# A change to a kernel

A Trainium2 kernel in raw Bass. Each change is traced through the code before it is run; then its result is given, and at the end why.

## The inputs

From the reference program:

~~~python
kernel_name = 'mk_flamingo_gated_d4_seqx_r8_74ab02'
~~~

The reference program's inputs, by name, type and shape:

~~~text
x: float32 [32, 128, 128]
ctx_2048: float32 [32, 128, 256]
itok_Bx1_68_817: int32 [32, 1]
mask_BxS2_fk1: float32 [32, 128]
mask_BxS2_if0: int32 [32, 128]
g_xattn: float32 [4]
g_ffn: float32 [4]
L0_xattn_W_src: float32 [256, 256]
L0_xattn_b_src: float32 [256]
L0_xattn_W_tgt: float32 [128, 128]
L0_xattn_b_tgt: float32 [128]
L0_xattn_W_out: float32 [128, 256]
L0_xattn_b_out: float32 [128]
L0_ffn_W_gate: float32 [128, 8]
L0_ffn_b_gate: float32 [8]
L0_ffn_W1: float32 [8, 128, 128]
L0_ffn_b1: float32 [8, 128]
L0_ffn_W2: float32 [8, 128, 128]
L0_ffn_b2: float32 [8, 128]
L1_xattn_W_in: float32 [128, 128]
L1_xattn_b_in: float32 [128]
L1_xattn_g_res: float32 [128]
L1_xattn_g_init: float32 [256]
L1_ffn_router_w: float32 [128, 16]
L1_ffn_wg_r: float32 [16, 128, 32]
L1_ffn_wu_r: float32 [16, 128, 32]
L1_ffn_wd_r: float32 [16, 32, 128]
L1_ffn_wg_s: float32 [2, 128, 64]
L1_ffn_wu_s: float32 [2, 128, 64]
L1_ffn_wd_s: float32 [2, 64, 128]
L2_xattn_Wq: float32 [128, 1024]
L2_xattn_Wkv: float32 [256, 2048]
L2_xattn_null_kv: float32 [2, 64]
L2_xattn_Wout: float32 [1024, 128]
L2_xattn_ln_scale: float32 [128]
L2_xattn_ln_bias: float32 [128]
L2_ffn_attention_mask: float32 [4, 1, 512, 512]
L2_ffn_position_ids: int32 [4, 512]
L2_ffn_router_w: float32 [128, 1]
L2_ffn_router_b: float32 [1]
L2_ffn_wq: float32 [128, 128]
L2_ffn_wk: float32 [128, 128]
L2_ffn_wv: float32 [128, 128]
L2_ffn_wo: float32 [128, 128]
L2_ffn_w1: float32 [128, 512]
L2_ffn_w2: float32 [512, 128]
L2_ffn_ln1: float32 [128]
L2_ffn_ln2: float32 [128]
L3_xattn_b: float32 [128]
L3_ffn_W_exp: float32 [128, 512]
L3_ffn_b_exp: float32 [512]
L3_ffn_up_weights: float32 [9, 256, 2, 2]
L3_ffn_up_bias: float32 [512]
L3_ffn_down_weights: float32 [9, 256, 2, 2]
L3_ffn_W_con: float32 [512, 128]
L3_ffn_b_con: float32 [128]
L3_ffn_down_bias: float32 [128]
~~~

## The kernel

This version passes the check below. Parts that the changes do not touch are left out, as marked.

~~~python
from contextlib import ExitStack
import concourse.bass as bass
from concourse import mybir
F32 = mybir.dt.float32
BF16 = mybir.dt.bfloat16
I32 = mybir.dt.int32
U32 = mybir.dt.uint32
ALU = mybir.AluOpType
ACT = mybir.ActivationFunctionType
AX = mybir.AxisListType
P = 128
NB = 32
D = 128
DC = 256
G4 = 4
TURNS4 = NB // G4
TURNS2 = NB // 2
EPS_LN = 1e-5
# ... lines 19 to 24 left out
def done(n):
    return n + BASE
def bc(ap, shape):
    return ap.broadcast_to(shape)
def setup_block(nc, K, A):
    with ExitStack() as c:
        def sb(name, shape, dt=F32):
            return c.enter_context(nc.sbuf_tensor(name, shape, dt))
        def sem(name):
            return c.enter_context(nc.semaphore(name))
# ... lines 35 to 73 left out
            def _(act):
                K.load_weights(act, 0)
                act.wait_ge(small_loaded, 96)
                nc.scalar.activation(K.tg[:, :], gates[:, :], ACT.Tanh).then_inc(K.gates_ready, 1)
# ... lines 78 to 116 left out
            def _(pe):
                pe.wait_ge(lens_ready, 1)
                nc.tensor.matmul(K.J[:, 0, 0:NB], upto[:, :], lens[:, :], start=True, stop=True).then_inc(counted, 1)
                pe.wait_ge(ends_hot_ready, 1)
                for b in range(NB):
                    m = nc.tensor.matmul(K.J[:, 1, b:b + 1], ends_hot[:, b, :], K.ones_bf[:, 0:1], start=True, stop=True)
                m.then_inc(counted, 1)
                pe.wait_ge(marks_ready, 1)
                nc.tensor.matmul(K.J[:, 0, 0:NB], upto[:, :], ends[:, :], start=True, stop=True).then_inc(counted, 1)
# ... lines 126 to 141 left out
    def __init__(self, nc, c, tag, groups, seqs, first, extra, psum_steps, shared=()):
# ... lines 143 to 159 left out
        def sem(name):
            return c.enter_context(nc.semaphore(f"{tag}_{name}"))
        self.scores_ready = sem("scores_ready")
        self.max_ready = sem("max_ready")
        self.shifted = sem("shifted")
# ... lines 165 to 172 left out
        self.ln_chain = sem("ln_chain")
        self.rstd_ready = sem("rstd_ready")
        self.centred_ready = sem("centred_ready")
        self.xn_ready = sem("xn_ready")
        self.wait_carried = sem("wait_carried")
        self.x_done = sem("x_done")
# ... lines 179 to 185 left out
        for ahead, step in sched:
# ... lines 187 to 191 left out
        for ahead, step in sched:
# ... lines 193 to 214 left out
        return done((2 if kind in self.shared else 1) * n)
def start_counts(engine, sems):
    for s in sems:
        engine.sem_inc(s, BASE)
# ... lines 219 to 221 left out
    def sb(name, shape, dt=F32):
        return c.enter_context(nc.sbuf_tensor(f"{tag}_{name}", shape, dt))
# ... lines 224 to 238 left out
        m = nc.tensor.transpose(K.T[:, s, h * P:(h + 1) * P], B.exp[:, s, h, :], K.w["ident"][:, :])
# ... lines 240 to 249 left out
def dve_shift(nc, K, v, a, B, it, k, g, scale, clamp=False):
# ... lines 251 to 261 left out
def act_exp(nc, K, act, a, B, it, k, g, scale, null=False):
# ... lines 263 to 289 left out
def pool_rstd(nc, K, pool, ln_chain, rstd_ready):
    pool.wait_ge(ln_chain, 7)
    for own in (slice(0, G4), slice(G4, NB)):
        nc.gpsimd.tensor_tensor(K.rstd[:, own], K.var[:, own], K.neg_half[:, own], ALU.pow).then_inc(rstd_ready, 1)
def pool_normalise(nc, K, pool, a, xn, turn, k):
    b = a.seqs * turn + k
    own = bass.ds(b, 1)
# ... lines 297 to 313 left out
        def sb(name, shape, dt=F32):
            return c.enter_context(nc.sbuf_tensor(f"l0_{name}", shape, dt))
        def sem(name):
            return c.enter_context(nc.semaphore(f"l0_{name}"))
# ... lines 318 to 324 left out
        xn = sb("xn", [P, 2, D])
        xnT = sb("xnT", [P, 5, P])
# ... lines 327 to 344 left out
        bias_summed = sem("bias_summed")
        bias_ready = sem("bias_ready")
        ln_chain = sem("ln_chain")
        rstd_ready = sem("rstd_ready")
        xn_ready = sem("xn_ready")
# ... lines 350 to 360 left out
        shifted = sem("shifted")
# ... lines 362 to 373 left out
        x_done = sem("x_done")
# ... lines 375 to 434 left out
                def turn(b):
                    pe.wait_ge(exp_ready, b + 1)
                    need(pe, turned_copied, b)
                    for h in range(H):
                        m = nc.tensor.transpose(K.T[:, h // 4, (h % 4) * P:(h % 4 + 1) * P], exp[:, b % 2, h, :], ident[:, :])
                    m.then_inc(turned, 1)
# ... lines 441 to 449 left out
                def turn_sums(b):
                    pe.wait_ge(sums_copied, b + 1)
                    for g in range(2):
                        m = nc.tensor.transpose(K.O[:, b % 2, 2 * P + g * P:2 * P + (g + 1) * P], sums[:, g, :], ident[:, :])
                    m.then_inc(sums_turned, 1)
# ... lines 455 to 532 left out
                def statistics(b):
                    v.wait_ge(x_done, b + 1)
                    nc.vector.bn_stats(K.st6[:, b, :], K.x[:, b, :])
# ... lines 536 to 572 left out
                def copy_sums(b):
                    act.wait_ge(summed, b + 1)
                    nc.scalar.copy(sums[:, :, :], K.O[:, b % 2, 0:2 * P].rearrange("p (g t) -> p g t", g=2)).then_inc(sums_copied, 1)
# ... lines 576 to 610 left out
                def residual(b):
                    need(pool, x_done, b - 1)
                    nc.gpsimd.tensor_tensor(xb[:, b % 2, :], K.x[:, b, :], gate_bias[:, :], ALU.add).then_inc(xb_ready, 1)
# ... lines 614 to 629 left out
def run_turns(engine, turn):
    with engine.Fori(0, TURNS4 // 2 - 1) as pair:
        turn(2 * pair, 0, False)
        turn(2 * pair + 1, 1, False)
    turn(TURNS4 - 2, 0, False)
    turn(TURNS4 - 1, 1, True)
def normalise4(nc, K, v, it, xn, xn_ready, used):
    v.wait_ge(used, done(it))
    for j in range(G4):
        b = 4 * it + j
        n = nc.vector.tensor_scalar(xn[:, j, :], K.x[:, b, :], K.mean[:, bass.ds(b, 1)], K.rstd[:, bass.ds(b, 1)],
                                    ALU.subtract, ALU.mult)
    n.then_inc(xn_ready, 1)
# ... lines 643 to 659 left out
    shape = [P, 2, experts]
# ... lines 661 to 675 left out
def middle_layers(nc, K, A):
# ... lines 677 to 680 left out
    CH = 5
    T = TURNS4
    N = CH * T
# ... lines 684 to 688 left out
    with ExitStack() as c:
        def sb(name, shape, dt=F32):
            return c.enter_context(nc.sbuf_tensor(f"m_{name}", shape, dt))
        def sem(name):
            return c.enter_context(nc.semaphore(f"m_{name}"))
        xn = sb("xn", [P, G4, D])
        xnT = sb("xnT", [P, 3, G4 * P])
# ... lines 696 to 701 left out
        hidden = sb("hidden", [P, 4, G4 * P])
        ln_chain = sem("ln_chain")
        rstd_ready = sem("rstd_ready")
        prepared = sem("prepared")
        xn_ready = sem("xn_ready")
        xn_turned = sem("xn_turned")
        xnT_ready = sem("xnT_ready")
# ... lines 709 to 721 left out
        h_ready = sem("h_ready")
        relu_ready = sem("relu_ready")
        weighed = sem("weighed")
        y_ready = sem("y_ready")
        x_done = sem("x_done")
# ... lines 727 to 799 left out
        shifted = sem("shifted")
# ... lines 801 to 832 left out
        with nc.Block() as block:
# ... lines 834 to 923 left out
            def _(pe):
                ident = K.w["ident"]
                pe.wait_ge(K.w_loaded[1], K.w_count[1])
                def rows(t):
                    pe.wait_ge(xn_ready, t + 1)
                    need(pe, xnT_ready, t)
                    need(pe, dep_ready, t - 2)
                    for j in range(G4):
                        m = nc.tensor.transpose(K.T[:, 0, j * P:(j + 1) * P], xn[:, j, :], ident[:, :])
                    m.then_inc(xn_turned, 1)
# ... lines 934 to 988 left out
                def first(t, e):
                    n = E * t + e
                    need(pe, relu_ready, n - 2)
                    nc.tensor.matmul(h_banks[n % 3], K.w["w1_0"][:, e, :], xnT[:, t % 3, :], start=True, stop=True).then_inc(h_ready, 1)
                def second(t, e):
                    n = E * t + e
                    pe.wait_ge(weighed, n + 1)
                    for j in range(G4):
                        m = nc.tensor.matmul(K.O[:, t % 2, j * P:(j + 1) * P], hidden[:, n % 4, j * P:(j + 1) * P],
                                             K.w["w2_0"][:, e, :], start=False, stop=(e == E - 1 and j == G4 - 1), skip_group_check=True)
                    m.then_inc(y_ready, 1)
# ... lines 1000 to 1041 left out
                def down(n):
# ... lines 1043 to 1052 left out
                    for j in range(G4):
                        m = nc.tensor.matmul(K.T[:, t % 2, j * P:(j + 1) * P], hidden1[:, n % 4, j * P:(j + 1) * P],
                                             K.w["wd1"][:, ch, :], start=(ch == 0 and j == 0), stop=(ch == CH - 1 and j == G4 - 1),
                                             skip_group_check=True)
# ... lines 1057 to 1121 left out
            def _(act):
                def copy_rows(t):
                    act.wait_ge(xn_turned, t + 1)
                    nc.scalar.copy(xnT[:, t % 3, :], K.T[:, 0, :]).then_inc(xnT_ready, 1)
# ... lines 1126 to 1228 left out
            def _(v):
# ... lines 1230 to 1278 left out
                def finish(t):
                    v.wait_ge(y_ready, E * (t + 1))
                    xs = K.x[:, turn_of(t), :]
# ... lines 1282 to 1315 left out
                    nc.vector.tensor_tensor(hot[:, :, :], bc(K.w["ident"][:, :].unsqueeze(1), [P, G4, P]),
                                            bc(K.plug[:, turn_of(t)].unsqueeze(2), [P, G4, P]), ALU.mult).then_inc(hot_ready, 1)
# ... lines 1318 to 1405 left out
                def finish1(t):
                    v.wait_ge(y1_ready, CH * (t + 1))
                    xs = K.x[:, turn_of(t), :]
                    nc.vector.scalar_tensor_tensor(out=xs, in0=by_seq(K.T[:, t % 2, :]), scalar=half_gate[:, 0:1], in1=xs,
                                                   op0=ALU.mult, op1=ALU.add).then_inc(x1_done, 1)
                def statistics(t):
                    v.wait_ge(x1_done, t + 1)
                    v.wait_ge(mid_moments_ready, t + 1)
                    for j in range(G4):
                        nc.vector.bn_stats(K.st6[:, G4 * t + j, :], K.x[:, G4 * t + j, :])
# ... lines 1416 to 1518 left out
def layer2_attention(nc, K, A):
    H, HD, NT = 16, 64, 8
    UNITS = 2 * NB
    HALF = NT // 2
    scale = float(HD) ** -0.5
    with ExitStack() as c:
        def sb(name, shape, dt=F32):
            return c.enter_context(nc.sbuf_tensor(f"l2_{name}", shape, dt))
        def sem(name):
            return c.enter_context(nc.semaphore(f"l2_{name}"))
        ctxT = sb("ctxT", [P, 4, 2, P])
        xn = sb("xn", [P, 2, D])
        xnT = sb("xnT", [P, 2, P])
# ... lines 1532 to 1555 left out
        prepared = sem("prepared")
        ln_chain = sem("ln_chain")
        rstd_ready = sem("rstd_ready")
        xn_ready = sem("xn_ready")
# ... lines 1560 to 1570 left out
        shifted = sem("shifted")
# ... lines 1572 to 1584 left out
        x_done = sem("x_done")
# ... lines 1586 to 1592 left out
        with nc.Block() as block:
# ... lines 1594 to 1612 left out
            def _(pe):
                pe.wait_ge(K.w_loaded[4], K.w_count[4])
                ident = K.w["ident"]
# ... lines 1616 to 1664 left out
                def turn(b, i):
                    u = 2 * b + i
                    pe.wait_ge(weighed, u + 1)
                    need(pe, turned_copied, u)
                    for n in range(NT):
                        m = nc.tensor.transpose(K.T[:, n // HALF, (n % HALF) * P:(n % HALF + 1) * P], exp[:, u % 2, n, 0:P], ident[:, :])
                    m.then_inc(turned, 1)
# ... lines 1672 to 1850 left out
            def _(act):
# ... lines 1852 to 1854 left out
                def copy_keys(b, i):
                    act.wait_ge(k_ready, 2 * b + i + 1)
                    nc.scalar.activation(kT[:, b % 2, HALF * i:HALF * i + HALF, :], tiles(K.J[:, i, :]), ACT.Identity,
                                         bias=neg_nullk[:, 0:1]).then_inc(k_copied, 1)
# ... lines 1859 to 1871 left out
                def copy_attended(b, i):
                    act.wait_ge(summed, 2 * b + i + 1)
                    nc.scalar.activation(attnT[:, b % 2, HALF * i:HALF * i + HALF, :], tiles(K.O[:, i, :]), ACT.Identity,
                                         bias=K.w["nullv"][:, 0:1]).then_inc(attn_copied, 1)
# ... lines 1876 to 1902 left out
            def _(pool):
# ... lines 1904 to 1908 left out
                def normalise(b):
                    pool.wait_ge(rstd_ready, 1 if b < G4 else 2)
                    need(pool, x_turned, b - 1)
                    nc.gpsimd.tensor_scalar(xn[:, b % 2, :], K.x[:, b, :], K.mean[:, b:b + 1], K.rstd[:, b:b + 1],
                                            ALU.subtract, ALU.mult).then_inc(xn_ready, 1)
# ... lines 1914 to 1919 left out
                def out_rstd(b):
# ... lines 1921 to 1923 left out
                    nc.gpsimd.tensor_tensor(orstd[:, k:k + 1], ovar[:, k:k + 1], K.neg_half[:, 0:1], ALU.pow).then_inc(orstd_ready, 1)
                def residual(b):
                    need(pool, x_done, b - 1)
                    nc.gpsimd.tensor_tensor(xb[:, b % 2, :], K.x[:, b, :], gbias[:, :], ALU.add).then_inc(xb_ready, 1)
                def router_scale(t):
                    own = slice(G4 * t, G4 * t + G4)
                    pool.wait_ge(router_var, t + 1)
                    nc.gpsimd.tensor_tensor(K.rstd[:, own], K.var[:, own], K.neg_half[:, own], ALU.pow).then_inc(router_rstd, 1)
                def router_rows(k):
                    pool.wait_ge(router_rstd, k // G4 + 1)
                    nc.gpsimd.tensor_scalar(K.ctx[:, k, 0:D], K.x[:, k, :], K.moments[:, k, 0:1], K.rstd[:, k:k + 1],
                                            ALU.subtract, ALU.mult).then_inc(router_xn, 1)
# ... lines 1936 to 1963 left out
def layer2_ffn(nc, K, A):
# ... lines 1965 to 1967 left out
    F = 512
    CH = F // P
    RC = 9
    XT = D + RC
    LAST = NB - G4
# ... lines 1973 to 1975 left out
    with ExitStack() as c:
        def sb(name, shape, dt=F32):
            return c.enter_context(nc.sbuf_tensor(f"f2_{name}", shape, dt))
        def sem(name):
            return c.enter_context(nc.semaphore(f"f2_{name}"))
# ... lines 1981 to 2035 left out
        h_ready = sem("h_ready")
        gelu_ready = sem("gelu_ready")
        x_done = sem("x_done")
        xs, tabs = xt[:, :, 0:D], xt[:, :, D:XT]
# ... lines 2040 to 2044 left out
        with nc.Block() as block:
            @block.sync
            def _(sp):
                sp.dma_start(pos_i[:, :], A["posT"]).then_inc(loaded, 16)
                sp.dma_start(maskr[:, :, :], A["L2_ffn_attention_mask"].rearrange("b o q k -> q (b o) k")[0:P, :, 0:P])\
                    .then_inc(loaded, 16)
                for r in range(4):
                    for i in range(3):
                        row = 32 * r + i
                        sp.dma_start(K.kbias_rows[row:row + 1, :].rearrange("o (b k) -> o b k", b=NB), K.part32[:, i, :])\
                            .then_inc(K.kbias_moved, 16)
                sp.wait_ge(loaded, 32)
            @block.tensor
            def _(pe):
                ident = K.w["ident"]
# ... lines 2060 to 2063 left out
                nc.tensor.transpose(K.S[0:NB, 0, 0:P], wr[:, :], ident[:, :]).then_inc(event["router_turned"], 1)
# ... lines 2065 to 2088 left out
                m.then_inc(event["rows_turned"], 1)
# ... lines 2090 to 2094 left out
                pe.wait_ge(event["folded"], 1)
# ... lines 2096 to 2167 left out
                for ch in range(CH):
                    pe.wait_ge(gelu_ready, done(ch - 1))
                    nc.tensor.matmul(K.S[:, ch % 2, :], w1[:, ch * P:(ch + 1) * P], xsT[:, :], start=True, stop=True)\
                        .then_inc(h_ready, 1)
                pe.wait_ge(gelu_ready, done(CH))
# ... lines 2173 to 2189 left out
            def _(act):
# ... lines 2191 to 2200 left out
                nc.scalar.copy(half2[:, :, :, :].rearrange("p a b s -> p a (b s)"), K.O[:, :, :]).then_inc(event["half_kept"], 1)
                act.wait_ge(event["rows_turned"], 1)
                nc.scalar.copy(xsT[:, :], K.S[:, 0, :]).then_inc(event["xsT"], 1)
# ... lines 2204 to 2222 left out
                for half in range(2):
                    own = slice(2 * half, 2 * half + 2)
                    act.wait_ge(event["shifted"], half + 1)
# ... lines 2226 to 2235 left out
                nc.scalar.copy(xsT[:, :], K.O[:, 0, :]).then_inc(event["x1nT"], 1)
                for ch in range(CH):
                    act.wait_ge(h_ready, done(ch + 1))
                    nc.scalar.activation(hT[:, ch, :], K.S[:, ch % 2, :], ACT.Gelu_apprx_tanh).then_inc(gelu_ready, 1)
            @block.gpsimd
            def _(pool):
                own = slice(LAST, NB)
                nc.gpsimd.memset(sel2[:, :, :, :], 0.0).then_inc(event["cleared"], 1)
                nc.gpsimd.memset(qT2[:, :, :], 0.0).then_inc(event["cleared"], 1)
                nc.gpsimd.memset(pad[:, :], 0.0).then_inc(event["cleared"], 1)
                pool.wait_ge(event["variances"], 1)
                nc.gpsimd.tensor_tensor(K.rstd[:, own], K.var[:, own], K.neg_half[:, own], ALU.pow).then_inc(event["rstd"], 1)
                pool.wait_ge(event["ms1"], 1)
                nc.gpsimd.tensor_tensor(rs[:, :], ms[:, :], K.neg_half[:, 0:NG], ALU.pow).then_inc(event["rs1"], 1)
                pool.wait_ge(event["ms2"], 1)
                pool.wait_ge(event["qkv_scaled"], NG)
                nc.gpsimd.tensor_tensor(rs[:, :], ms[:, :], K.neg_half[:, 0:NG], ALU.pow).then_inc(event["rs2"], 1)
            @block.vector
            def _(v):
# ... lines 2255 to 2261 left out
                last = slice(LAST, NB)
# ... lines 2263 to 2383 left out
                for half in range(2):
                    own = slice(2 * half, 2 * half + 2)
# ... lines 2386 to 2392 left out
                link(nc.vector.tensor_tensor(x1[:, :, :], xs, by_group(K.J[:, 1, :]), ALU.add))
# ... lines 2394 to 2401 left out
                link(nc.vector.tensor_tensor(x1[:, :, :], x1[:, :, :], by_group(K.O[:, 1, :]), ALU.add))
# ... lines 2403 to 2405 left out
                for half in range(2):
                    for j in range(4):
# ... lines 2408 to 2410 left out
                        nc.vector.scalar_tensor_tensor(out=to, in0=back_banks[i].rearrange("p (g two d) -> p g two d", g=2, two=2),
                                                       scalar=K.tg[:, 6:7], in1=to, op0=ALU.mult, op1=ALU.add).then_inc(x_done, 1)
                    v.wait_ge(x_done, 4 * half + 4)
                    for b in range(16 * half, 16 * half + 16):
                        nc.vector.bn_stats(K.st6[:, b, :], K.x[:, b, :])
# ... lines 2416 to 2425 stand in the diff
        def sem(name):
            return c.enter_context(nc.semaphore(f"l3_{name}"))
        kT = sb("kT", [P, 4, P])
# ... lines 2429 to 2431 left out
        xn = sb("xn", [P, 2, D])
        qT = sb("qT", [P, 2, P])
        top = sb("top", [P, 2, 8])
        exp = sb("exp", [P, 2, 8, P])
        expT = sb("expT", [P, 2, 8, P])
# ... lines 2437 to 2442 stand in the diff
        constants_set = sem("constants_set")
        keys_ready = sem("keys_ready")
        values_ready = sem("values_ready")
        xn_ready = sem("xn_ready")
# ... lines 2447 to 2450 left out
        shifted = sem("shifted")
# ... lines 2452 to 2454 left out
        summed = sem("summed")
        sums_copied = sem("sums_copied")
        sums_turned = sem("sums_turned")
# ... lines 2458 to 2463 stand in the diff
        with nc.Block() as block:
            @block.sync
            def _(sp):
                for b in range(NB):
# ... lines 2468 to 2477 stand in the diff
                    nc.tensor.transpose(K.O[:, 1, 0:P], xn[:, b % 2, :], ident[:, :]).then_inc(xn_turned, 1)
                def score(u):
                    b, h = divmod(u, 2)
# ... lines 2481 to 2483 left out
                    need(pe, shifted, u - 1)
                    bank = scores(u)
                    for r in (2 * h, 2 * h + 1):
                        own = slice(32 * r, 32 * r + 32)
                        nc.tensor.matmul(bank[:, r % 2, :], qT[own, b % 2, :], kz[own, b % 2, :, :], start=True, stop=False)
                    for r in (2 * h, 2 * h + 1):
                        own = slice(32 * r, 32 * r + 3)
                        bias = bc(K.kbias_rows[own, b * P:(b + 1) * P].unsqueeze(1), [3, 4, P])
                        m = nc.tensor.matmul(bank[:, r % 2, :], K.ones_bf[own, :], bias, start=False, stop=True)
                    m.then_inc(scores_ready, 1)
# ... lines 2494 to 2499 stand in the diff
                def values(u):
                    b, h = divmod(u, 2)
                    pe.wait_ge(turned_copied, u + 1)
# ... lines 2503 to 2505 left out
                    for i in range(8):
                        r, j = 2 * h + i // 4, i % 4
                        m = nc.tensor.matmul(K.O[C * j:C * j + C, 0, r * P:(r + 1) * P], vx[:, b % 2, 4 * r + j, :],
                                             expT[:, u % 2, i, :], start=True, stop=True)
                    m.then_inc(summed, 1)
                def turn_sums(b):
                    pe.wait_ge(sums_copied, b + 1)
                    pe.wait_ge(query_ready, min(b + 4, NB))
                    need(pe, normed, b)
# ... lines 2515 to 2520 stand in the diff
                score(1)
                for u in range(UNITS):
                    b, h = divmod(u, 2)
                    if u + 2 < UNITS:
                        score(u + 2)
                    if h == 0 and b + 2 < NB:
                        turn_x(b + 2)
# ... lines 2528 to 2537 stand in the diff
                nc.vector.memset(vx[:, :, :, HD:HD + 1], 1.0).then_inc(constants_set, 1)
# ... lines 2539 to 2544 stand in the diff
                    v.wait_ge(scores_ready, u + 1)
                    nc.vector.tensor_reduce(top[:, s, :], grid, AX.X, ALU.max).then_inc(max_ready, 1)
                    v.wait_ge(max_ready, u + 1)
                    need(v, turned, u - 1)
                    nc.vector.tensor_tensor(exp[:, s, :, :], grid, bc(top[:, s, :].unsqueeze(2), [P, 8, P]), ALU.subtract)\
                        .then_inc(shifted, 1)
                def norm(b):
                    s = b % 2
                    grid = K.O[:, 1, :].rearrange("p (h c) -> p h c", c=C)
                    v.wait_ge(sums_turned, b + 1)
                    nc.vector.reciprocal(rec[:, s, :].unsqueeze(2), grid[:, :, HD:HD + 1]).then_inc(recip_ready, 1)
                    v.wait_ge(recip_ready, b + 1)
                    need(v, x_done, b - 1)
                    nc.vector.tensor_tensor(upd[:, s, :].rearrange("p (h d) -> p h d", h=H), grid[:, :, 0:HD],
# ... lines 2559 to 2577 stand in the diff
                    act.wait_ge(xn_turned, b + 1)
                    need(act, scores_ready, 2 * (b - 1))
                    nc.scalar.mul(qT[:, b % 2, :], K.O[:, 1, 0:P], float(HD) ** -0.5).then_inc(query_ready, 1)
                def exponent(u):
                    act.wait_ge(shifted, u + 1)
# ... lines 2583 to 2587 left out
                def copy_sums(b):
                    act.wait_ge(summed, 2 * b + 2)
                    need(act, sums_turned, b)
                    nc.scalar.copy(sums[:, :, :], K.O[:, 0, :].rearrange("p (r t) -> p r t", r=4)).then_inc(sums_copied, 1)
# ... lines 2592 to 2594 left out
                for u in range(UNITS):
                    b, h = divmod(u, 2)
                    if u + 1 < UNITS:
                        exponent(u + 1)
                    if h == 0 and b + 2 < NB:
                        copy_query(b + 2)
# ... lines 2601 to 2607 stand in the diff
                def rstd(t):
                    own = slice(G4 * t, G4 * t + G4)
                    nc.gpsimd.tensor_tensor(K.rstd[:, own], K.var[:, own], K.neg_half[:, own], ALU.pow).then_inc(rstd_ready, 1)
                def normalise(b):
                    pool.wait_ge(rstd_ready, b // G4 + 1)
                    need(pool, xn_turned, b - 1)
                    nc.gpsimd.tensor_scalar(xn[:, b % 2, :], K.x[:, b, :], K.mean[:, b:b + 1], K.rstd[:, b:b + 1],
                                            ALU.subtract, ALU.mult).then_inc(xn_ready, 1)
# ... lines 2616 to 2620 left out
                def gated_values(b):
                    need(pool, summed, 2 * (b - 1))
                    nc.gpsimd.tensor_scalar(vx[:, b % 2, :, 0:HD], K.ctx[:, b, D:DC].rearrange("p (h d) -> p h d", h=H),
                                            K.tg[:, 3:4], None, ALU.mult).then_inc(values_ready, 1)
# ... lines 2625 to 2630 stand in the diff
                keys(0)
                normalise(1)
                keys(1)
                gated_values(0)
                for b in range(NB):
# ... lines 2636 to 2639 left out
                        keys(b + 2)
                    if b + 1 < NB:
# ... lines 2642 to 2771 stand in the diff
     ("w_src", [P, 2, DC], "w_srcT", "(c p) o -> p c o", False),
     ("w_tgt", [P, P], "w_tgtT", None, False),
# ... lines 2774 to 2825 left out
def clear_semaphores(nc):
    free = sorted(int(s) for s in nc.released_uncleared_semaphores)
    with nc.Block() as block:
        @block.gpsimd
        def _(pool):
            first = free[0]
            for i, s in enumerate(free):
                if i + 1 == len(free) or free[i + 1] != s + 1:
                    pool.sem_clear(range(first, s + 1))
                    if i + 1 < len(free):
                        first = free[i + 1]
def program(nc, A, out):
    with ExitStack() as c:
        def sb(name, shape, dt=F32):
            return c.enter_context(nc.sbuf_tensor(name, shape, dt))
        def ps(name):
            return c.enter_context(nc.psum_tensor(name, [P, 2, 512], F32))
        def sem(name):
            return c.enter_context(nc.semaphore(name))
# ... lines 2845 to 2848 left out
        K = Buffers()
        K.ctx, K.ctx_loaded = sb("ctx", [P, NB, DC]), [sem(f"context_loaded{i}") for i in range(TURNS4)]
        K.x, K.st6 = sb("x", [P, NB, D]), sb("st6", [P, NB, 6])
        K.plug = sb("plug", [P, NB])
        K.st6c = sb("st6c", [P, NB, 6])
        K.mean, K.var, K.rstd = sb("mean", [P, NB]), sb("var", [P, NB]), sb("rstd", [P, NB])
        K.lna, K.lnb = sb("lna", [P, NB]), sb("lnb", [P, NB])
        K.moments, K.logits = sb("moments", [P, NB, 2]), sb("logits", [P, NB])
        K.tg, K.neg_half = sb("tg", [P, 8]), sb("neg_half", [P, NB])
        K.ones_row, K.ones_bf, K.ones_f = sb("ones_row", [1, P]), sb("ones_bf", [P, P], BF16), sb("ones_f", [P, P])
        K.neg32, K.part32 = sb("neg32", [NB, P], BF16), sb("part32", [NB, 3, P], BF16)
        K.S, K.T, K.O, K.J = ps("S"), ps("T"), ps("O"), ps("J")
        K.gates_ready = sem("gates_ready")
        K.w_loaded = [sem(f"weights{i}_loaded") for i in range(len(WEIGHTS))]
        K.w_count = [16 * len(w) for w in WEIGHTS]
        weights.update({name: early.enter_context(nc.sbuf_tensor("w_" + name, shapes[name], F32)) for name in shapes
                        if name in short_lived})
        K.w = weights
        def load_weights(engine, i):
            for name, shape, source, order, spread in WEIGHTS[i]:
                src = A[source] if not order else A[source].rearrange(order, p=P)
                if spread:
                    src = bc(src, shape)
                dst = weights[name]
                engine.dma_start(dst[tuple(slice(None) for _ in shape)], src).then_inc(K.w_loaded[i], 16)
        K.load_weights = load_weights
        setup_block(nc, K, A)
        layer0_attention(nc, K, A)
        clear_semaphores(nc)
        middle_layers(nc, K, A)
        layer2_attention(nc, K, A)
        early.close()
# ... lines 2881 to 2888 stand in the diff
    d = {}
    for n in ("x", "g_xattn", "g_ffn", "mask_BxS2_fk1", "itok_Bx1_68_817", "L3_xattn_b"):
# ... lines 2891 to 2908 left out
    d["up_rows"] = np.concatenate([f["L3_ffn_W_exp"][:, None, :], np.broadcast_to(f["L3_ffn_b_exp"], (P, 1, 512))], axis=1)
# ... lines 2910 to 2950 left out
    own = (row[:, None] // SEL == row[None, :] // SEL) & (row[None, :] % SEL != SEL - 1)
# ... lines 2952 to 2958 left out
def kernel(**inputs):
# ... lines 2960 to 2963 left out
    arrays, A = {}, {}
    for name, a in laid_out(inputs).items():
        arrays[f"in_{name}"] = a
        A[name] = nc.dram_tensor(f"in_{name}", a.shape, _mybir.dt.from_np(a.dtype), kind="ExternalInput").ap()
# ... lines 2968 to 2971 left out
~~~

## The check

Each version is built for the chip and then run in the instruction-level simulator with its race detector on. The run must end, and the outputs must be finite and agree with the reference within bounds. A version can fail by a data race, a semaphore race, a deadlock, NaN or inf, wrong values, a read of memory that it has not written, or a refusal by the build. The simulator fills memory that was never written with NaN and refuses most reads of bytes that still belong to an earlier tile. The race detector takes semaphore waits and drains, with what follows from them, as order. Queue order serves between TensorE's matmuls and transposes, except in the row-tile case below; on another engine it does not order a compute instruction's write after an earlier compute instruction's read, whatever the distance. It also counts as data races, when nothing orders them, two engines on one PSUM bank and 32-partition quadrant, reads included; two matmuls from different row tiles of one tiling mode into one bank and quadrant; and two Pool instructions in which different Q7 cores both read or both write the same 16 partitions, the cores being counted from each operand's start partition. A wait on an engine's compute instruction covers its earlier compute instructions. Most reads of SBUF or PSUM bytes last written under another tensor's name are refused, padding included.

## Change 1, to the kernel above

~~~diff
--- before.py
+++ after.py
@@ -2416,10 +2416,13 @@
 def need(engine, sem, n):
     if n > 0:
         engine.wait_ge(sem, n)
-def layer3_attention(nc, K, A):
+def last_layer(nc, K, A, out):
     H, HD = 16, 8
     UNITS = 2 * NB
     C = 32
+    CH = 4
+    T = TURNS4
+    N = CH * T
     with ExitStack() as c:
         def sb(name, shape, dt=F32):
             return c.enter_context(nc.sbuf_tensor(f"l3_{name}", shape, dt))
@@ -2437,6 +2440,17 @@
         sums = sb("sums", [P, 4, P])
         rec = sb("rec", [P, 2, H])
         upd = sb("upd", [P, 2, D])
+        ln_sum = sb("ln_sum", [P, G4])
+        ln_gap = sb("ln_gap", [P, G4])
+        ln_m2 = sb("ln_m2", [P, G4])
+        row_mean = sb("row_mean", [P, NB])
+        row_rstd = sb("row_rstd", [P, NB])
+        rows = sb("rows", [P, G4, D])
+        rowsT = sb("rowsT", [P, 2, G4 * P])
+        hidden = sb("hidden", [P, 2, G4 * P])
+        w_con = sb("w_con", [P, CH, D])
+        h_bias = sb("h_bias", [P, CH])
+        y_bias = sb("y_bias", [P, D])
         ln_chain = sem("ln_chain")
         rstd_ready = sem("rstd_ready")
         keys_loaded = [sem(f"keys_loaded{k}") for k in range(4)]
@@ -2458,6 +2472,21 @@
         recip_ready = sem("recip_ready")
         normed = sem("normed")
         x_done = sem("x_done")
+        folded = sem("folded")
+        bias_summed = sem("bias_summed")
+        prepared = sem("prepared")
+        stats_ready = sem("stats_ready")
+        row_chain = sem("row_chain")
+        row_rstd_ready = sem("row_rstd_ready")
+        rows_ready = sem("rows_ready")
+        rows_turned = sem("rows_turned")
+        rows_copied = sem("rows_copied")
+        h_ready = sem("h_ready")
+        gelu_ready = sem("gelu_ready")
+        y_ready = sem("y_ready")
+        x_biased = sem("x_biased")
+        y_done = sem("y_done")
+        stored = sem("stored")
         counted = sem("counted")
         def scores(u):
             return K.S if u % 2 == 0 else K.J
@@ -2468,10 +2497,21 @@
                     need(sp, scores_ready, 2 * (b - 3))
                     sp.dma_start(kT[:, b % 4, :], A["ctxT"].rearrange("b (c p) t -> p b c t", p=P)[:, b, 0, :])\
                         .then_inc(keys_loaded[b % 4], 16)
+                for t in range(T):
+                    own = slice(G4 * t, G4 * t + G4)
+                    sp.wait_ge(y_done, t + 1)
+                    sp.dma_start(out.rearrange("b t f -> t b f")[:, own, :], K.x[:, own, :]).then_inc(stored, 16)
+                sp.wait_ge(stored, 16 * T)
             @block.tensor
             def _(pe):
+                ident = K.w["ident"]
+                for ch in range(CH):
+                    nc.tensor.transpose(K.T[:, 0, ch * P:(ch + 1) * P], K.w["down_rows"][:, 0, ch * P:(ch + 1) * P], ident[:, :])
+                for ch in range(CH):
+                    m = nc.tensor.matmul(K.T[:, 1, ch:ch + 1], K.w["up_rows"][0:1, 1, ch * P:(ch + 1) * P], K.ones_row[0:1, 0:1],
+                                         start=True, stop=True)
+                m.then_inc(folded, 1)
                 pe.wait_ge(K.kbias_moved, 16 * 12)
-                ident = K.w["ident"]
                 def turn_x(b):
                     pe.wait_ge(xn_ready, b + 1)
                     need(pe, normed, b - 3)
@@ -2494,6 +2534,8 @@
                 def turn(u):
                     pe.wait_ge(exp_ready, u + 1)
                     need(pe, turned_copied, u)
+                    if u == 0:
+                        pe.wait_ge(prepared, 2)
                     for i in range(8):
                         m = nc.tensor.transpose(K.T[:, i // 4, (i % 4) * P:(i % 4 + 1) * P], exp[:, u % 2, i, :], ident[:, :])
                     m.then_inc(turned, 1)
@@ -2515,6 +2557,33 @@
                     for r in range(4):
                         m = nc.tensor.transpose(K.O[:, 1, r * P:(r + 1) * P], sums[:, r, :], ident[:, :])
                     m.then_inc(sums_turned, 1)
+                def turn_rows(t):
+                    pe.wait_ge(rows_ready, t + 1)
+                    need(pe, rows_copied, t)
+                    if t == 0:
+                        pe.wait_ge(shifted, UNITS - 1)
+                    bank = K.S[:, 1, :] if t == 0 else K.T[:, 0, :]
+                    for j in range(G4):
+                        m = nc.tensor.transpose(bank[:, j * P:(j + 1) * P], rows[:, j, :], ident[:, :])
+                    m.then_inc(rows_turned, 1)
+                def first(n):
+                    t, ch = divmod(n, CH)
+                    if ch == 0:
+                        pe.wait_ge(rows_copied, t + 1)
+                    need(pe, gelu_ready, n - 1)
+                    nc.tensor.matmul(K.S[:, ch % 2, :], K.w["up_rows"][:, 0, ch * P:(ch + 1) * P], rowsT[:, t % 2, :],
+                                     start=True, stop=True).then_inc(h_ready, 1)
+                def second(n):
+                    t, ch = divmod(n, CH)
+                    pe.wait_ge(gelu_ready, n + 1)
+                    if t == 0:
+                        pe.wait_ge(shifted, UNITS)
+                    if ch == 0:
+                        need(pe, y_done, t - 1)
+                    for j in range(G4):
+                        m = nc.tensor.matmul(K.J[:, t % 2, j * P:(j + 1) * P], hidden[:, ch % 2, j * P:(j + 1) * P], w_con[:, ch, :],
+                                             start=(ch == 0 and j == 0), stop=(ch == CH - 1 and j == G4 - 1), skip_group_check=True)
+                    m.then_inc(y_ready, 1)
                 turn_x(0)
                 score(0)
                 turn_x(1)
@@ -2528,10 +2597,22 @@
                     if h == 1 and b > 0:
                         turn_sums(b - 1)
                     turn(u)
+                    if u == UNITS - 1:
+                        turn_rows(0)
                     if u > 0:
                         values(u - 1)
+                first(0)
+                first(1)
                 values(UNITS - 1)
-                turn_sums(NB - 1)
+                for n in range(N):
+                    t, ch = divmod(n, CH)
+                    second(n)
+                    if n + 2 < N:
+                        first(n + 2)
+                    if ch == 0 and t + 1 < T:
+                        turn_rows(t + 1)
+                    if n == 1:
+                        turn_sums(NB - 1)
             @block.vector
             def _(v):
                 nc.vector.memset(vx[:, :, :, HD + 1:C], 0.0).then_inc(constants_set, 1)
@@ -2539,6 +2620,12 @@
                 nc.vector.tensor_reduce(head4[:, :], K.w["head8"][:, :].rearrange("p (r l) -> p l r", r=4), AX.X, ALU.add)\
                     .then_inc(constants_set, 1)
                 ln_statistics(nc, K, v, ln_chain)
+                v.wait_ge(folded, 1)
+                nc.vector.tensor_copy(w_con[:, :, :], K.T[:, 0, :].rearrange("p (c d) -> p c d", c=CH)).then_inc(prepared, 1)
+                nc.vector.tensor_tensor(h_bias[:, :], K.T[:, 1, 0:CH], K.w["up_bias"][:, :], ALU.add).then_inc(prepared, 1)
+                nc.vector.tensor_tensor(y_bias[:, :], K.w["b_con"][:, :], K.w["down_bias"][:, :], ALU.add).then_inc(bias_summed, 1)
+                v.wait_ge(bias_summed, 1)
+                nc.vector.tensor_scalar(y_bias[:, :], y_bias[:, :], K.tg[:, 7:8], None, ALU.mult).then_inc(prepared, 1)
                 def shift(u):
                     s = u % 2
                     grid = scores(u)[:, :, :].rearrange("p a (h k) -> p (a h) k", k=P)
@@ -2559,19 +2646,48 @@
                                             bc(rec[:, s, :].unsqueeze(2), [P, H, HD]), ALU.mult).then_inc(normed, 1)
                 def statistics(b):
                     v.wait_ge(x_done, b + 1)
-                    nc.vector.bn_stats(K.st6[:, b, :], K.x[:, b, :])
+                    nc.vector.bn_stats(K.st6[:, b, :], K.x[:, b, :]).then_inc(stats_ready, 1)
+                def normalise_rows(t):
+                    v.wait_ge(row_rstd_ready, t + 1)
+                    need(v, rows_turned, t)
+                    for j in range(G4):
+                        b = G4 * t + j
+                        n = nc.vector.tensor_scalar(rows[:, j, :], K.x[:, b, :], row_mean[:, b:b + 1], row_rstd[:, b:b + 1],
+                                                    ALU.subtract, ALU.mult)
+                    n.then_inc(rows_ready, 1)
+                def copy_rows(t):
+                    v.wait_ge(rows_turned, t + 1)
+                    need(v, h_ready, CH * (t - 1))
+                    bank = K.S[:, 1, :] if t == 0 else K.T[:, 0, :]
+                    nc.vector.tensor_copy(rowsT[:, t % 2, :], bank).then_inc(rows_copied, 1)
+                def residual(t):
+                    xs = K.x[:, G4 * t:G4 * t + G4, :]
+                    v.wait_ge(y_ready, CH * (t + 1))
+                    v.wait_ge(x_biased, t + 1)
+                    nc.vector.scalar_tensor_tensor(out=xs, in0=K.J[:, t % 2, :].rearrange("p (j d) -> p j d", j=G4),
+                                                   scalar=K.tg[:, 7:8], in1=xs, op0=ALU.mult, op1=ALU.add).then_inc(y_done, 1)
                 shift(0)
                 for u in range(UNITS):
                     b, h = divmod(u, 2)
                     if u + 1 < UNITS:
                         shift(u + 1)
+                    if u + 2 == UNITS:
+                        normalise_rows(0)
                     if h == 1 and b > 0:
                         norm(b - 1)
                         if b > 1:
                             statistics(b - 2)
-                norm(NB - 1)
-                statistics(NB - 2)
-                statistics(NB - 1)
+                copy_rows(0)
+                for t in range(T):
+                    if t + 1 < T:
+                        normalise_rows(t + 1)
+                        copy_rows(t + 1)
+                    if t == 0:
+                        norm(NB - 1)
+                        statistics(NB - 2)
+                    residual(t)
+                    if t == 0:
+                        statistics(NB - 1)
             @block.scalar
             def _(act):
                 def copy_query(b):
@@ -2601,7 +2717,15 @@
                     copy_turned(u)
                     if h == 0 and b > 0:
                         copy_sums(b - 1)
-                copy_sums(NB - 1)
+                def gelu(n):
+                    act.wait_ge(h_ready, n + 1)
+                    need(act, y_ready, n - 1)
+                    nc.scalar.activation(hidden[:, n % 2, :], K.S[:, n % 2, :], ACT.Gelu, bias=h_bias[:, n % CH:n % CH + 1])\
+                        .then_inc(gelu_ready, 1)
+                for n in range(N):
+                    gelu(n)
+                    if n == 1:
+                        copy_sums(NB - 1)
             @block.gpsimd
             def _(pool):
                 pool.wait_ge(constants_set, 3)
@@ -2625,6 +2749,29 @@
                 def add(b):
                     pool.wait_ge(normed, b + 1)
                     nc.gpsimd.tensor_tensor(K.x[:, b, :], K.x[:, b, :], upd[:, b % 2, :], ALU.add).then_inc(x_done, 1)
+                def row_statistics(t):
+                    own = slice(G4 * t, G4 * t + G4)
+                    step = 8 * t
+                    pool.wait_ge(stats_ready, G4 * t + G4)
+                    nc.gpsimd.tensor_tensor(ln_sum[:, :], K.st6[:, own, 1], K.st6[:, own, 4], ALU.add).then_inc(row_chain, 1)
+                    nc.gpsimd.tensor_tensor(ln_gap[:, :], K.st6[:, own, 1], K.st6[:, own, 4], ALU.subtract).then_inc(row_chain, 1)
+                    nc.gpsimd.tensor_tensor(ln_m2[:, :], K.st6[:, own, 2], K.st6[:, own, 5], ALU.add).then_inc(row_chain, 1)
+                    pool.wait_ge(row_chain, step + 3)
+                    nc.gpsimd.tensor_scalar(row_mean[:, own], ln_sum[:, :], 0.5, None, ALU.mult).then_inc(row_chain, 1)
+                    nc.gpsimd.tensor_tensor(ln_gap[:, :], ln_gap[:, :], ln_gap[:, :], ALU.mult).then_inc(row_chain, 1)
+                    nc.gpsimd.tensor_scalar(ln_m2[:, :], ln_m2[:, :], 1.0 / D, EPS_LN, ALU.mult, ALU.add).then_inc(row_chain, 1)
+                    pool.wait_ge(row_chain, step + 6)
+                    nc.gpsimd.tensor_scalar(ln_gap[:, :], ln_gap[:, :], 0.25, None, ALU.mult).then_inc(row_chain, 1)
+                    pool.wait_ge(row_chain, step + 7)
+                    nc.gpsimd.tensor_tensor(ln_m2[:, :], ln_gap[:, :], ln_m2[:, :], ALU.add).then_inc(row_chain, 1)
+                    pool.wait_ge(row_chain, step + 8)
+                    nc.gpsimd.tensor_tensor(row_rstd[:, own], ln_m2[:, :], K.neg_half[:, 0:G4], ALU.pow).then_inc(row_rstd_ready, 1)
+                    pool.wait_ge(row_rstd_ready, t + 1)
+                def add_bias(t):
+                    own = K.x[:, G4 * t:G4 * t + G4, :]
+                    pool.wait_ge(rows_ready, t + 1)
+                    pool.wait_ge(prepared, 3)
+                    nc.gpsimd.tensor_tensor(own, own, bc(y_bias[:, :].unsqueeze(1), [P, G4, D]), ALU.add).then_inc(x_biased, 1)
                 pool.wait_ge(ln_chain, 7)
                 rstd(0)
                 normalise(0)
@@ -2642,130 +2789,15 @@
                         gated_values(b + 1)
                     if b > 1:
                         add(b - 2)
+                    if b > 5 and b % G4 == 2:
+                        row_statistics((b - 6) // G4)
                 add(NB - 2)
+                add_bias(0)
                 add(NB - 1)
-def layer3_ffn(nc, K, A, out):
-    CH = 4
-    with ExitStack() as c:
-        def sb(name, shape, dt=F32):
-            return c.enter_context(nc.sbuf_tensor(f"f3_{name}", shape, dt))
-        def sem(name):
-            return c.enter_context(nc.semaphore(f"f3_{name}"))
-        xn = sb("xn", [P, G4, D])
-        xnT = sb("xnT", [P, 2, G4 * P])
-        hidden = sb("hidden", [P, 2, G4 * P])
-        w_con = sb("w_con", [P, CH, D])
-        h_bias = sb("h_bias", [P, CH])
-        y_bias = sb("y_bias", [P, D])
-        ln_chain = sem("ln_chain")
-        rstd_ready = sem("rstd_ready")
-        xn_ready = sem("xn_ready")
-        xn_used = sem("xn_used")
-        xnT_ready = sem("xnT_ready")
-        folded = sem("folded")
-        prepared = sem("prepared")
-        h_ready = sem("h_ready")
-        gelu_ready = sem("gelu_ready")
-        y_ready = sem("y_ready")
-        x_done = sem("x_done")
-        stored = sem("stored")
-        bias_summed = sem("bias_summed")
-        x_biased = sem("x_biased")
-        with nc.Block() as block:
-            @block.sync
-            def _(sp):
-                with sp.Fori(0, TURNS4) as it:
-                    sp.wait_ge(x_done, done(it + 1))
-                    sp.dma_start(out.rearrange("b t f -> t b f")[:, bass.ds(G4 * it, G4), :], K.x[:, bass.ds(G4 * it, G4), :])\
-                        .then_inc(stored, 16)
-                sp.wait_ge(stored, 16 * TURNS4)
-            @block.gpsimd
-            def _(pool):
-                pool_rstd(nc, K, pool, ln_chain, rstd_ready)
-                pool.wait_ge(prepared, 3)
-                for t in range(TURNS4):
-                    pool.wait_ge(xn_ready, done(t + 1))
-                    own = K.x[:, G4 * t:G4 * t + G4, :]
-                    nc.gpsimd.tensor_tensor(own, own, bc(y_bias[:, :].unsqueeze(1), [P, G4, D]), ALU.add).then_inc(x_biased, 1)
-            @block.tensor
-            def _(pe):
-                start_counts(pe, [xn_used, h_ready, y_ready])
-                for ch in range(CH):
-                    nc.tensor.transpose(K.O[:, 0, ch * P:(ch + 1) * P], K.w["down_rows"][:, 0, ch * P:(ch + 1) * P], K.w["ident"][:, :])
-                for ch in range(CH):
-                    m = nc.tensor.matmul(K.O[:, 1, ch:ch + 1], K.w["up_rows"][0:1, 1, ch * P:(ch + 1) * P], K.ones_row[0:1, 0:1],
-                                         start=True, stop=True)
-                m.then_inc(folded, 1)
-                pe.wait_ge(prepared, 3)
-                def rows(it):
-                    pe.wait_ge(xn_ready, done(it + 1))
-                    pe.wait_ge(xnT_ready, done(it))
-                    for j in range(G4):
-                        m = nc.tensor.transpose(K.T[:, 0, j * P:(j + 1) * P], xn[:, j, :], K.w["ident"][:, :])
-                    m.then_inc(xn_used, 1)
-                def first(it, s, ch):
-                    if ch == 0:
-                        pe.wait_ge(xnT_ready, done(it + 1))
-                    pe.wait_ge(gelu_ready, done(CH * it + ch - 1))
-                    nc.tensor.matmul(K.S[:, ch % 2, :], K.w["up_rows"][:, 0, ch * P:(ch + 1) * P], xnT[:, s, :],
-                                     start=True, stop=True).then_inc(h_ready, 1)
-                def turn(it, s, last):
-                    pe.wait_ge(x_done, done(it - 1))
-                    for ch in range(CH):
-                        pe.wait_ge(gelu_ready, done(CH * it + ch + 1))
-                        for j in range(G4):
-                            m = nc.tensor.matmul(K.J[:, s, j * P:(j + 1) * P], hidden[:, ch % 2, j * P:(j + 1) * P],
-                                                 w_con[:, ch, :], start=(ch == 0 and j == 0), stop=(ch == CH - 1 and j == G4 - 1),
-                                                 skip_group_check=True)
-                        m.then_inc(y_ready, 1)
-                        if ch + 2 < CH:
-                            first(it, s, ch + 2)
-                        elif not last:
-                            first(it + 1, 1 - s, ch + 2 - CH)
-                        if ch == 0 and not last:
-                            rows(it + 1)
-                rows(0)
-                first(0, 0, 0)
-                first(0, 0, 1)
-                run_turns(pe, turn)
-            @block.scalar
-            def _(act):
-                start_counts(act, [gelu_ready])
-                act.wait_ge(prepared, 3)
-                with act.Fori(0, TURNS4) as it:
-                    for ch in range(CH):
-                        act.wait_ge(h_ready, done(CH * it + ch + 1))
-                        act.wait_ge(y_ready, done(CH * it + ch - 1))
-                        nc.scalar.activation(hidden[:, ch % 2, :], K.S[:, ch % 2, :], ACT.Gelu, bias=h_bias[:, ch:ch + 1])\
-                            .then_inc(gelu_ready, 1)
-            @block.vector
-            def _(v):
-                ln_statistics(nc, K, v, ln_chain)
-                start_counts(v, [xn_ready, xnT_ready, x_done])
-                v.wait_ge(folded, 1)
-                nc.vector.tensor_copy(w_con[:, :, :], K.O[:, 0, :].rearrange("p (c d) -> p c d", c=CH)).then_inc(prepared, 1)
-                nc.vector.tensor_tensor(h_bias[:, :], K.O[:, 1, 0:CH], K.w["up_bias"][:, :], ALU.add).then_inc(prepared, 1)
-                nc.vector.tensor_tensor(y_bias[:, :], K.w["b_con"][:, :], K.w["down_bias"][:, :], ALU.add).then_inc(bias_summed, 1)
-                v.wait_ge(bias_summed, 1)
-                nc.vector.tensor_scalar(y_bias[:, :], y_bias[:, :], K.tg[:, 7:8], None, ALU.mult).then_inc(prepared, 1)
-                v.wait_ge(rstd_ready, 1)
-                def copy_rows(it, s):
-                    v.wait_ge(xn_used, done(it + 1))
-                    v.wait_ge(h_ready, done(CH * (it - 1)))
-                    nc.vector.tensor_copy(xnT[:, s, :], K.T[:, 0, :]).then_inc(xnT_ready, 1)
-                def turn(it, s, last):
-                    if not last:
-                        normalise4(nc, K, v, it + 1, xn, xn_ready, xn_used)
-                        copy_rows(it + 1, 1 - s)
-                    v.wait_ge(y_ready, done(CH * (it + 1)))
-                    v.wait_ge(x_biased, 1 + it)
-                    xs = K.x[:, bass.ds(G4 * it, G4), :]
-                    nc.vector.scalar_tensor_tensor(out=xs, in0=K.J[:, s, :].rearrange("p (j d) -> p j d", j=G4),
-                                                   scalar=K.tg[:, 7:8], in1=xs, op0=ALU.mult, op1=ALU.add).then_inc(x_done, 1)
-                normalise4(nc, K, v, 0, xn, xn_ready, xn_used)
-                v.wait_ge(rstd_ready, 2)
-                copy_rows(0, 0)
-                run_turns(v, turn)
+                for t in range(1, T):
+                    add_bias(t)
+                    if t == 1:
+                        row_statistics(T - 1)
 WEIGHTS = [
     [("ident", [P, P], "c_ident", None, False),
      ("head16", [P, 8], "c_head16", None, False),
@@ -2881,8 +2913,7 @@
         clear_semaphores(nc)
         K.kbias_rows, K.kbias_moved = sb("kbias_rows", [P, NB * P], BF16), sem("kbias_moved")
         layer2_ffn(nc, K, A)
-        layer3_attention(nc, K, A)
-        layer3_ffn(nc, K, A, out)
+        last_layer(nc, K, A, out)
 def laid_out(inputs):
     import numpy as np
     f = {n: np.asarray(v) for n, v in inputs.items()}
~~~

### Trace

1. Hunks in order.
 - `last_layer` replaces `layer3_attention`, with `CH=4`, `T=8`, `N=32`.
 - New SBUF: `ln_sum`, `ln_gap`, `ln_m2`, `row_mean`, `row_rstd`, `rows`, `rowsT`, `hidden`, `w_con`, `h_bias`, `y_bias`. Fifteen semaphores are new.
 - SP: output DMAs on `y_done`.
 - PE: weight folding into `K.T` at the start; `turn(0)` waits `prepared` 2; `turn_rows`, `first`, `second` on K.S, K.T and K.J; tail reordered.
 - DVE: `prepared` work, `normalise_rows`, `copy_rows`, `residual`, new tail.
 - ACT: `gelu`, with `copy_sums(31)` after `gelu(1)`.
 - Pool: `row_statistics`, `add_bias`.
 - `layer3_ffn` is removed and the call changed.

2. Space and semaphores. Growth per partition is 48+256+2048+4096+4096+2048+16+512, about 13 KiB. The old FFN had similar tiles in its own stack. The full total cannot be formed because the weights list is left out. The old pair of functions held more semaphores than the merged one, since ln_chain, rstd_ready, xn_ready and x_done appeared twice.

3. Start of the block. PE transposes `down_rows` into K.T bank 0 and puts four one-column products into bank 1, then increments `folded`. Were these weights loaded by then? The printed openings of the old attention streams and of the old FFN hold no weight-load wait for them, so the wait apparently lies in an earlier, left-out line; the source is not printed. DVE waits `folded` 1, copies bank 0 (`prepared` 1), and adds bank 1 (`prepared` 2). `turn(0)`, which is next to write K.T, has `pe.wait_ge(prepared, 2)`. That covers both reads and also the K=1 row tile followed by a full-array write. PE waits for nothing before `folded`, so the DVE wait is met. `y_bias` is read back only after `bias_summed` 1.

4. Who orders `h_bias` for ACT and `w_con` for PE? `gelu(0)` waits `h_ready` 1. `first(0)` waited `rows_copied` 1, a DVE increment after `prepared`. `second` follows `turn(0)`. Both hold.

5. Pool statistics. Trips are b=6,10,...,30, giving t=0..6, and t=7 comes after `add_bias(1)`. At b=6 Pool waits `stats_ready` 4, which is `statistics(3)`, issued in DVE iteration b=5 after `norm(4)`. That needs `x_done` 4, Pool's `add(3)` of trip 5. Pool already needed `norm(4)` for `add(4)`, so the wait reaches no further stage. At b=30 it waits 28, `statistics(27)`, in DVE iteration 29.

6. Chain counts: 3+3+1+1=8 per step, matching `step = 8 * t`. The square of `ln_gap` comes after +3, its scaling after +6, the sum after +7, and pow after +8. The final `row_rstd_ready` wait orders the next turn's overwrites. The Trainium skill's GPSIMD page says successive Pool instructions are no barrier between cores; here every operand starts at partition 0 and every dependence has a wait. The value is (M2a+M2b)/128 + eps + gap²/4, the variance of two 64-element halves, and the mean is half the sum. This is correct.

7. K.x of turn t. `row_rstd_ready` t+1 implies `stats_ready` 4t+4, hence all four adds. `normalise_rows(t)` reads, then `rows_ready` releases `add_bias(t)`, then `x_biased` releases `residual(t)`, then `y_done` releases the DMA. For t=7, `statistics(31)` waits `x_done` 32. bn_stats reads precede `rows_ready` on DVE and a wait on it covers them. There is no gap.

8. K.S handover. Even units use S, the last being u=62. `turn_rows(0)` waits `shifted` 63, so `shift(62)` has finished with both S banks, and the row-tiled score products have completed too. It writes S bank 1; `copy_rows(0)` reads it; `first(0)` waits `rows_copied` 1, which protects `first(1)` writing bank 1. From n=2, `gelu_ready` n-1 means `gelu(n-2)` has read the bank.

9. K.J. `second(0)` waits `shifted` 64, so unit 63 is done with both banks. Turn 2 returns to bank 0 after `y_done` 1, and turn 7 to bank 1 after `y_done` 6. `start` is only at ch=0, j=0 of a bank; the other columns of ch=0 find cleared bits and overwrite. Other groups use S, T and O, so none clears these bits.

10. K.T from t=1. Might `turn_rows(1)` land on exponentials not yet copied? `values(63)` already made PE wait `turned_copied` 64. Afterwards `need(pe, rows_copied, t)` protects t=2..7.

11. SBUF buffers. `rows` is rewritten after `rows_turned` t. `rowsT[t % 2]` is rewritten after `h_ready` 4(t-1), all four products of turn t-2. `hidden[n % 2]` is rewritten after `y_ready` n-1, which is `second(n-2)`.

12. Tail, run for a cycle. PE u=63: `turn_sums(30)`, `turn(63)`, `turn_rows(0)`. DVE issued `normalise_rows(0)` at u=62 right after `shift(63)`, which needs `turned` 62, earlier on PE. PE then does `values(62)` and `first(0)`, needing `copy_rows(0)`. DVE reaches that after `norm(30)` (`sums_turned` 31, already issued) and `statistics(29)` (`add(29)`, Pool trip 31). ACT: `gelu(0)`, `gelu(1)`, then `copy_sums(31)` on `summed` 64. `values(63)` follows `first(1)` and needs no later ACT work in the printed lines; 2503 to 2505 are left out.

13. PE n=0: `second(0)`, `first(2)`, `turn_rows(1)`; DVE has supplied `rows_ready` 2 after `copy_rows(0)`. n=1: `second(1)`, `first(3)`, `turn_sums(31)`, needing `sums_copied` 32, which ACT gives before `gelu(2)`. DVE: `copy_rows(1)`, `norm(31)`, `statistics(30)` (`x_done` 31). Pool's `add(30)` needs `normed` 31, and `add_bias(0)` needs `rows_ready` 1. `residual(0)` needs `y_ready` 4 and `x_biased` 1. `statistics(31)` needs `add(31)`, which needs `normed` 32. No circle.

14. Middle, t=3: `second(12)` needs `y_done` 2, given by `residual(1)`. `turn_rows(4)` at n=12 feeds `copy_rows(4)`, ahead of `residual(3)`. `first(16)` at n=14 finds `rows_copied` 5. Last: `row_statistics(7)` needs `stats_ready` 32, given at DVE t=0, long before `normalise_rows(7)` at t=6. `add_bias(7)` needs `rows_ready` 8, and SP ends at `stored` 128.

15. Operands. Pool touches only SBUF, DVE takes one PSUM input at most, ACT reads PSUM and writes SBUF. Bank O: `turn_sums(31)` waits `normed` 31 and `query_ready` 32, so neither DVE nor ACT is on bank 1, while `copy_sums(31)` reads bank 0.

16. No fault is found. The riskiest new access is `turn_rows(0)` writing K.S bank 1 while attention still runs, closed by `pe.wait_ge(shifted, UNITS - 1)`, with `first(0)`'s wait on `rows_copied` behind it. What remains open is the earlier loading of the FFN weights and the space total. The forecast is a pass.

Verdict before the run: it passes the check (chance of passing: 86 in 100).

### Result

The version passed the check. It also gave the right result on a Trainium2 chip.

## Why change 1 passed

A near version deadlocked:

~~~text
DeadlockException: Deadlock detected!
simulate(): machine quiescent with 12 timeline(s) still parked — deadlock:
  Core 0: PL waits for an instruction of its own.
  Core 0: PL is stuck at I-18493 (TensorScalarPtr, kernel.py:2760): l3_row_chain (Sem175) is 51 and must be >= 59. PL I-18493 (TensorScalarPtr, kernel.py:2760) would add 1, but PL is stuck at it; 4 more instructions would add to it.
  Core 0: PE is stuck at I-16649 (EventSemaphore, just before kernel.py:2567): l3_rows_ready (Sem173) is 4 and must be >= 5. DVE I-17417 (TensorScalarPtr, kernel.py:2655) would add 1, but comes 5 instructions after I-17411, where DVE is stuck; 3 more instructions would add to it.
[cut]
~~~

From that version to this one:

~~~diff
--- before.py
+++ after.py
@@ -2790,6 +2790,6 @@
                     if b > 1:
                         add(b - 2)
-                    if b > 8 and b % G4 == 1:
-                        row_statistics((b - 9) // G4)
+                    if b > 5 and b % G4 == 2:
+                        row_statistics((b - 6) // G4)
                 add(NB - 2)
                 add_bias(0)
~~~

The place that could most easily have broken is the coverage of `row_statistics`. `step = 8 * t` assumes that all earlier turns ran, since each adds 8 to `row_chain`. Here `b > 5 and b % G4 == 2` fires at b = 6, 10, ..., 30, so t = 0..6 (seven calls), and `if t == 1: row_statistics(T - 1)` adds t = 7. The wait of turn 7 is 56+3 = 59, and 7·8+3 = 59 is reached.

The near version's `b > 8 and b % G4 == 1` fires at b = 9, ..., 29, so only t = 0..5. Turn 6 is never computed. Turn 7 finds 6·8+3 = 51 and waits for 59, which is exactly the message. The stuck TensorScalarPtr is likely the `row_mean` one, and the 4 further adders in that call agree.

Pool thus stops after `add_bias(1)`, with `x_biased` at 2. DVE is likely stuck at `residual(2)`, which waits for 3, before `normalise_rows(4)`, so PE's `turn_rows(4)` sees `rows_ready` 4 instead of 5. The rule comes from the code and the message: a wait on a fixed count needs every counted increment to be issued.

In the passing version `statistics(4t+3)` needs only an `add` that Pool has already issued, so moving the calls to the earlier trips closes no circle.

The trace in hindsight. Steps 5 and 6 decided it: the calls cover t = 0..7 and add 8 each. Neither stated that a skipped turn would leave the count 8 short.

Step 2 is false: "The old pair of functions held more semaphores than the merged one". The removed function held 14 and the merged one adds 15, so the old pair held one fewer.

The result settles the doubts about the space total, the loading of the FFN weights (step 3) and the left-out lines behind step 12, all of which rested on unprinted code. The simulator pass and the separate chip run both gave the right result.

To carry over. When per-turn work is moved into another loop under a modulo condition and its waits use counts such as `8 * t`, list the exact turns that the condition and the tail calls produce, and check that each occurs once and in order before the wait that counts them.
